# Earlier start and finer double-buffered loading for the one-hot tables built in `prepare()`, with matching changes in `destinations()` and the final layer's step loop

A Trainium2 kernel in Tile, reviewed for correctness before it was run.

## The reference

~~~python
import numpy as np
import jax
import jax.numpy as jnp
def _softmax(x, axis=-1):
    return jax.nn.softmax(x, axis=axis)
def _gelu(x):
    return jax.nn.gelu(x, approximate=True)
def _silu(x):
    return jax.nn.silu(x)
def _sigmoid(x):
    return jax.nn.sigmoid(x)
def _layernorm(x, axis=-1, eps=1e-05):
    m = jnp.mean(x, axis=axis, keepdims=True)
    v = jnp.var(x, axis=axis, keepdims=True)
    return (x - m) / jnp.sqrt(v + eps)
def _scatter_add(tgt, idx, src, axis=0):
    return tgt.at[idx].add(src)
def _segment_sum(src, seg, n):
    return jax.ops.segment_sum(src, seg, n)
kernel_name = 'mk_gnn_resnorm_d2_gnn_r16_d9120f'
def setup_inputs(seed: int=0):
    np.random.seed(seed)
    _w = jnp.asarray
    def _rec_inputs():
        import jax
        import jax.numpy as jnp
        _gk = jax.random.key(seed)
        x = -0.0003713 + 1 * jax.random.normal(jax.random.fold_in(_gk, 1), (6250, 256), jnp.float32)
        src = jax.random.randint(jax.random.fold_in(_gk, 2), (100000,), 0, 6250, jnp.int32)
        dst = jnp.minimum((6250 * jax.random.uniform(jax.random.fold_in(_gk, 3), (100000,)) ** 2.0).astype(jnp.int32), 99999)
        _o = jnp.argsort(dst, stable=True)
        src = src[_o]
        dst = dst[_o]
        edge_type_8 = jax.random.randint(jax.random.fold_in(_gk, 12), (100000,), 0, 8, jnp.int32)
        return (x, src, dst, edge_type_8)
    x, src, dst, edge_type_8 = _rec_inputs()
    def _L0_gnn_setup():
        import jax, jax.numpy as jnp
        import numpy as np
        N, E, D, R, L = (3125, 15625, 256, 8, 3)
        key = jax.random.key(seed)
        k = jax.random.split(key, 7)
        scale = 1.0 / np.sqrt(D)
        x = jax.random.normal(k[0], (N, D), dtype=jnp.float32)
        edge_index = jax.random.randint(k[1], (2, E), 0, N, dtype=jnp.int64)
        edge_type = jax.random.randint(k[2], (E,), 0, R, dtype=jnp.int64)
        W_rel = jax.random.normal(k[3], (L, R, D, D), dtype=jnp.float32) * scale
        W_root = jax.random.normal(k[4], (L, D, D), dtype=jnp.float32) * scale
        bias = jax.random.normal(k[5], (L, D), dtype=jnp.float32) * 0.02
        return {'x': x, 'edge_index': edge_index, 'edge_type': edge_type, 'W_rel': W_rel, 'W_root': W_root, 'bias': bias}
    _L0_gnn_all = _L0_gnn_setup()
    _L0_gnn_in = {k: v for k, v in _L0_gnn_all.items() if k in ('W_rel', 'W_root', 'bias')}
    del _L0_gnn_all
    def _L1_gnn_setup():
        import jax, jax.numpy as jnp
        import numpy as np
        N, IN_CH, HEADS, OUT_CH, E = (3125, 256, 4, 64, 50000)
        key = jax.random.key(seed)
        k1, k2, k3, k4, k5 = jax.random.split(key, 5)
        x = jax.random.normal(k1, (N, IN_CH), dtype=jnp.float32)
        edge_index = jax.random.randint(k2, (2, E), 0, N, dtype=jnp.int64)
        bw = float(np.sqrt(6.0 / (IN_CH + HEADS * OUT_CH)))
        ba = float(np.sqrt(6.0 / (HEADS + OUT_CH)))
        weight = jax.random.uniform(k3, (IN_CH, HEADS * OUT_CH), jnp.float32, -bw, bw)
        attn_l = jax.random.uniform(k4, (HEADS, OUT_CH), jnp.float32, -ba, ba)
        attn_r = jax.random.uniform(k5, (HEADS, OUT_CH), jnp.float32, -ba, ba)
        return {'x': x, 'edge_index': edge_index, 'weight': weight, 'attn_l': attn_l, 'attn_r': attn_r}
    _L1_gnn_all = _L1_gnn_setup()
    _L1_gnn_in = {k: v for k, v in _L1_gnn_all.items() if k in ('weight', 'attn_l', 'attn_r')}
    del _L1_gnn_all
    return {'x': x, 'src': src, 'dst': dst, 'edge_type_8': edge_type_8, 'L0_gnn_W_rel': _L0_gnn_in['W_rel'], 'L0_gnn_W_root': _L0_gnn_in['W_root'], 'L0_gnn_bias': _L0_gnn_in['bias'], 'L1_gnn_weight': _L1_gnn_in['weight'], 'L1_gnn_attn_l': _L1_gnn_in['attn_l'], 'L1_gnn_attn_r': _L1_gnn_in['attn_r']}
def reference(x, src, dst, edge_type_8, L0_gnn_W_rel, L0_gnn_W_root, L0_gnn_bias, L1_gnn_weight, L1_gnn_attn_l, L1_gnn_attn_r):
    import jax
    import jax.numpy as jnp
    def _L0_gnn_ref(x, edge_index, edge_type, W_rel, W_root, bias):
        import jax, jax.numpy as jnp
        import numpy as np
        N, E, D, R, L = (3125, 15625, 256, 8, 3)
        src, dst = (edge_index[0], edge_index[1])
        n_layers = W_rel.shape[0]
        for l in range(n_layers):
            xr = jnp.einsum('nd,rde->rne', x, W_rel[l])
            msg = xr[edge_type, src]
            agg = jax.ops.segment_sum(msg, dst, num_segments=x.shape[0])
            x = jax.nn.relu(agg + x @ W_root[l] + bias[l])
        return x
    def _L1_gnn_ref(x, edge_index, weight, attn_l, attn_r):
        import jax, jax.numpy as jnp
        import numpy as np
        N, IN_CH, HEADS, OUT_CH, E = (3125, 256, 4, 64, 50000)
        heads, out_ch = attn_l.shape
        n = x.shape[0]
        xt = jnp.matmul(x, weight).reshape(-1, heads, out_ch)
        row, col = (edge_index[0], edge_index[1])
        alpha_l = jnp.einsum('ehd,hd->eh', xt[row], attn_l)
        alpha_r = jnp.einsum('ehd,hd->eh', xt[col], attn_r)
        alpha = jax.nn.softmax(jax.nn.leaky_relu(alpha_l + alpha_r, 0.01), axis=1)
        tmp = jnp.einsum('nh,nhd->nd', alpha[:n], xt[col[:n]])
        out = jnp.broadcast_to(tmp[:, None, :], (n, heads, out_ch))
        return out.reshape(n, heads * out_ch)
    edge_index = jnp.stack([src, dst])
    x = _layernorm(x + _L0_gnn_ref(x, edge_index, edge_type_8, L0_gnn_W_rel, L0_gnn_W_root, L0_gnn_bias), axis=-1)
    x = _layernorm(x + _L1_gnn_ref(x, edge_index, L1_gnn_weight, L1_gnn_attn_l, L1_gnn_attn_r), axis=-1)
    return x
~~~

## The kernel before

This version passed the check below.

Parts that the change does not touch are left out, as marked.

~~~python
import math
from contextlib import ExitStack
from itertools import chain
import concourse.bass as bass
import concourse.tile as tile
from concourse import bass_isa, mybir
from concourse.bass import ds
from concourse.masks import make_identity
from concourse._compat import with_exitstack
F32 = mybir.dt.float32
I32 = mybir.dt.int32
BF16 = mybir.dt.bfloat16
F32R = mybir.dt.float32r
U8 = mybir.dt.uint8
F16 = mybir.dt.float16
AF = mybir.ActivationFunctionType
ALU = mybir.AluOpType
AX = mybir.AxisListType
PSUM = bass.MemoryType.PSUM
SP = mybir.EngineType.SP
DRAM = bass.MemoryType.DRAM
DVE = mybir.EngineType.DVE
P = 128
EPS = 1e-5
GT = 4
NS = (4, 3)
PAD = 32
MARGIN = 800
CHUNK = 64
HOTS = (128, 192, 192)
FIRST = 32
SELS = 6
LOWS = 3
NEAR = 450
DB = 32
PREP_AT, PICK_AT, OPEN = 144, 150, 7
PIECE = 6
WB = 32
STEP, SLACK, HOT_US, DENSE_US, TURN_US = 5.0, 3.0, 1.9, 0.432, 0.45
AHEAD = 4
ALL, BOTH, HEAD, HEAVY, MID, END = (0, 1, 2), (1, 2), (0,), (0, 3), (1,), (2,)
LEAD = 10
CALM = 8
BEFORE = 6
GWIN = 256
GK = 8
GCW = 512
class Plan:
    def __init__(self, N, E, R):
# ... lines 50 to 54 left out
        for c in range(self.CH * P // WB):
            f = min(1.0, (c + 1) * WB * P / E)
            step = 2.0 * N * f / E
            self.W.append(min(PAD, math.ceil(P * step + 5 * math.sqrt(P) * step + 2)))
        self.WMAX = max(self.W)
        self.THS = [self.skipped(h) for h in HOTS]
# ... lines 61 to 63 left out
        for c in range(max(HOTS) // CHUNK):
            a, b = (E * math.sqrt(n * CHUNK / N) for n in (c, c + 1))
            self.bands.append((max(0, math.floor((a - NEAR - P) / P)),
                               math.ceil((b + NEAR + P) / P)))
        self.TC = self.bands[-1][1]
        self.K1 = self.TC + -self.TC % GT
        mid = (self.T + self.TH) // 2
        self.TM = min(range(mid - 16, mid + 16),
# ... lines 72 to 76 left out
    def skipped(self, hot):
        t = 0
        while self.hot_high(t) < hot - 0.01:
            t += 1
        return t - t % GT
# ... lines 82 to 95 left out
    def rows_of(self, n):
        m = self.E * (math.sqrt((n + 1) / self.N) - math.sqrt(n / self.N))
        return math.ceil((m + 5.5 * math.sqrt(m)) / P)
    def high(self, t):
        return max(self.N * ((P * (t + 1) + MARGIN) / self.E) ** 2, 127.0)
    def low(self, t):
        low = self.N * (max(0.0, P * t - MARGIN) / self.E) ** 2 - 1.0
        return max(low, self.base + 1.0) if t >= self.TH else low
# ... lines 104 to 122 left out
):
    nc = tc.nc
    N, D = x.shape
    E = src.shape[0]
    L, R = w_rel.shape[0], w_rel.shape[1]
    H, DH = attn_l.shape
    KC = D // P
    pl = Plan(N, E, R)
    NT, T, CH, WMAX = pl.NT, pl.T, pl.CH, pl.WMAX
    LAST = N - (NT - 1) * P
    assert R * WMAX * KC <= 512 and E >= NT * P and NT <= P and NT % GT <= 1
    const = ctx.enter_context(tc.tile_pool(name="const", bufs=1))
    dram = ctx.enter_context(tc.tile_pool(name="dram", bufs=1, space=DRAM))
    xs = [x] + [dram.tile([N, D], F32, name=f"x{l}") for l in range(1, L)]
    xb = [dram.tile([N, 3 * D], BF16, name="xb0")] + [dram.tile([N + 1, 3 * D], BF16, name=f"xb{l}") for l in range(1, L)]
    flag = const.tile([1, 1], I32, name="flag")
# ... lines 139 to 143 left out
def fast(tc, const, pl, x, xs, xb, src, dst, edge_type, w_rel, w_root, bias, weight,
         attn_l, attn_r, out, flag):
    nc = tc.nc
    N, D = x.shape
    E = src.shape[0]
    L, R = w_rel.shape[0], w_rel.shape[1]
    H, DH = attn_l.shape
    KC = D // P
    NT, T, CH, WMAX = pl.NT, pl.T, pl.CH, pl.WMAX
    KR = KC * R
    with ExitStack() as top:
        tab = top.enter_context(tc.tile_pool(name="tab", bufs=1))
        ident = tab.tile([P, P], F32, name="ident")
        idx = tab.tile([P, CH * P], I32, name="idx")
        key = tab.tile([P, CH * P], BF16, name="key")
        pos = tab.tile([1, CH * P], I32, name="pos")
        iota_p = tab.tile([P, 1], F32, name="iota_p")
        eps = tab.tile([P, 1], F32, name="eps")
        bias_b = tab.tile([P, L, D], F32, name="bias_b")
        w1x = tab.tile([P, KC, D + 2 * H], F32, name="w1x")
        altab = tab.tile([P, NT, H], F32, name="altab")
        al3 = tab.tile([P, 3, NT, H], BF16, name="al3")
        ga = tab.tile([P, NT, H], F32, name="ga")
        hif = tab.tile([P, NT], F32, name="hif")
        dt = tab.tile([P, NT], F32, name="dt")
        yT0 = tab.tile([P, KC, P], F32, name="yT0")
        A = tab.tile([P, NT, CHUNK * R], U8, name="A")
        psi = top.enter_context(tc.tile_pool(name="psi", bufs=1, space=PSUM))
        iota = psi.tile([P, max(R * WMAX, NT * R)], F32, name="iota")
        hd = tab.tile([P, pl.TC], F32, name="hd")
        key1 = tab.tile([P, pl.K1 - pl.THS[-1]], BF16, name="key1")
        first = [t for _, g in pl.order(pl.THS[-1])[:BEFORE] for t in g]
        away = {t: n for n, t in enumerate(sorted(first))}
        idx1 = tab.tile([P, len(away)], I32, name="idx1")
        rel1 = tab.tile([P, len(away)], F32, name="rel1")
        iota16 = tab.tile([P, NT * R], F16, name="iota16")
        dram = top.enter_context(tc.tile_pool(name="lanes", bufs=1, space=DRAM))
        lane = dram.tile([NT * P], I32, name="lane")
        edges = dram.tile([2 * P * P], I32, name="edges")
        cnts = [dram.tile([P, NT * CHUNK * R], U8, name=f"cnts{c}")
                for c in range(max(HOTS) // CHUNK)]
        with tc.tile_pool(name="ps_p", bufs=2, space=PSUM) as ps_p:
            tables(tc, pl, ps_p, src, dst, edge_type, ident, idx, key, pos, iota, iota_p,
                   lane, edges, hd, key1, iota16, hif, dt, flag, R, H)
        y = dram.tile([NT * P, D], F32, name="y")
        hp = top.enter_context(tc.tile_pool(name="hp", bufs=1))
        with ExitStack() as s:
            wp = s.enter_context(tc.tile_pool(name="wp", bufs=1))
            sp = s.enter_context(tc.tile_pool(name="sp", bufs=1))
            xp = s.enter_context(tc.tile_pool(name="xp", bufs=3))
            ps_w = s.enter_context(tc.tile_pool(name="ps_w", bufs=6, space=PSUM))
            ps_d = s.enter_context(tc.tile_pool(name="ps_d", bufs=1, space=PSUM))
            mp = s.enter_context(tc.tile_pool(name="mp", bufs=7))
            op = s.enter_context(tc.tile_pool(name="op", bufs=AHEAD + 2))
            S = [sp.tile([P, KR, n * P + PAD], F32, name=f"S{f}") for f, n in enumerate(NS)]
            keep = {}
            hold = {j: sp.tile([P, D], F32, name=f"hold{j}") for j in sorted(pl.shared(pl.TM))}
# ... lines 201 to 205 left out
            def load_w(l):
                q = nc.sync if l else nc.scalar
                wr = wp.tile([P, KC, R, D], F32, name="wr")
                wo = wp.tile([P, KC, D], F32, name="wo")
# ... lines 210 to 234 left out
def tables(tc, pl, ps_t, src, dst, edge_type, ident, idx, key, pos, iota, iota_p, lane, edges, hd,
           key1, iota16, hif, dt, flag, R, H):
    nc = tc.nc
    E, NT, T, CH, WMAX = pl.E, pl.NT, pl.T, pl.CH, pl.WMAX
    TF = E // P
    with tc.tile_pool(name="prep", bufs=1) as prep:
        make_identity(nc, ident)
        row = prep.tile([P, iota.shape[1]], F32, name="row")
# ... lines 243 to 246 left out
        tn = prep.tile([P, CH], F32, name="tn")
# ... lines 248 to 252 left out
        for i, (a, eng) in enumerate(((src, nc.sync), (dst, nc.scalar), (edge_type, nc.sync))):
            r = prep.tile([P, CH, P], I32, name=f"raw{i}")
# ... lines 255 to 267 left out
            flt.append(prep.tile([P, CH, P], F32, name=f"flt{i}"))
# ... lines 269 to 272 left out
        def turned(o, f, c0, c1):
            pt = ps_t.tile([P, 4 * P], F32, name="pt")
# ... lines 275 to 280 left out
        wm = prep.tile([P, CH], F32, name="wm")
# ... lines 282 to 284 left out
        wn = prep.tile([P, CH], F32, name="wn")
        nc.vector.tensor_scalar(wn, wm, 1.0, None, op0=ALU.add)
        lim = float(pl.N) / float(E) ** 2
        most = prep.tile([P, CH], F32, name="most")
# ... lines 289 to 292 left out
        least = prep.tile([P, CH], F32, name="least")
# ... lines 294 to 298 left out
        lo = prep.tile([P, CH], F32, name="lo")
        lo2 = prep.tile([P, CH], F32, name="lo2")
        base = prep.tile([P, CH], F32, name="base")
        nc.vector.tensor_scalar(base, tn, float(pl.TH) - 0.5, float(pl.base), op0=ALU.is_gt, op1=ALU.mult)
        hi = prep.tile([P, CH], F32, name="hi")
        posf = prep.tile([P, CH], F32, name="posf")
        qt = prep.tile([P, CH], F32, name="qt")
        at = prep.tile([P, CH], F32, name="at")
# ... lines 307 to 312 left out
        def place(o, c0, c1):
# ... lines 314 to 318 left out
            if m0 < m1 and c0 <= m0 < c1:
                up = prep.tile([P, 1], F32, name="up")
                m = prep.tile([P, 1], F32, name="m")
# ... lines 322 to 326 left out
        for c0, c1 in parts:
# ... lines 328 to 341 left out
            pr = ps_t.tile([P, 4 * P], F32, name="pt")
# ... lines 343 to 346 left out
        ph = ps_t.tile([P, 4 * P], F32, name="pt")
# ... lines 348 to 351 left out
        masked = prep.tile([P, 64], F32, name="masked")
# ... lines 353 to 360 left out
        hn_i = prep.tile([P, NT], I32, name="hn_i")
        nc.vector.tensor_scalar(hn_i, idx[:, :NT], 7, None, op0=ALU.arith_shift_right)
        nc.vector.tensor_copy(hif, hn_i)
        hi_i = prep.tile([P, 2, P], I32, name="hi_i")
        pk = prep.tile([P, 2, P], F32, name="pk")
        pl_f = prep.tile([P, 2, P], F32, name="pl_f")
        tail = prep.tile([P, 2, P], F32, name="tail")
        lane_f = prep.tile([P, 2, P], F32, name="lane_f")
# ... lines 369 to 392 left out
        lane_i = prep.tile([P, P], I32, name="lane_i")
# ... lines 394 to 396 left out
        a = prep.tile([P, CH], F32, name="a")
        b = prep.tile([P, CH], F32, name="b")
        bad = prep.tile([P, CH], F32, name="bad")
# ... lines 400 to 426 left out
        tot = prep.tile([P, 1], F32, name="tot")
        one = prep.tile([P, P], F32, name="one")
        nc.vector.memset(one, 1.0)
        nc.vector.tensor_reduce(tot, bad, AX.X, ALU.add)
        pf = ps_t.tile([P, 4 * P], F32, name="pt")
        nc.tensor.matmul(pf[:, 0:1], one, tot, start=True, stop=True)
        nc.vector.tensor_copy(flag, pf[0:1, 0:1])
def fold_weights(tc, mp, w1x, weight, attn_l, attn_r):
    nc = tc.nc
    D = weight.shape[0]
    H, DH = attn_l.shape
    KC = D // P
    nc.sync.dma_start(w1x[:, :, :D], weight.rearrange("(k p) e -> p k e", p=P))
    for i, a in enumerate((attn_r, attn_l)):
        t = mp.tile([P, GT, 3 * D], BF16, name="msg").rearrange("p q d -> p (q d)").bitcast(
# ... lines 442 to 449 left out
def layer(tc, pl, l, final, groups, ready, S, hold, A, hd, key1, edges, cnts, flag, idx, key, pos, iota,
          iota16, ident, load_w, bias_b, x, xs, xb, eps, w1x, altab, y, att, apart, keep, mp, op, xp, hp, ps_w, ps_d, H):
    nc = tc.nc
    N, D = x.shape
    KC = D // P
    R = S[0].shape[1] // KC
    NT = pl.NT
    LAST = N - (NT - 1) * P
    NG = len(groups)
    table = xs[l]
    TH, HOT = pl.THS[l], HOTS[l]
# ... lines 461 to 472 left out
    def onehot(i, groups=groups, TH=TH, HOT=HOT, ahead=False):
        g = groups[i][1]
        w = R * pl.W[g[0] // WB]
        if ahead or split(i):
            oh = op.tile([P, GT, R * pl.WMAX], BF16, name="oh")
# ... lines 478 to 493 left out
    def gather(i):
        g = groups[i][1]
        msg = mp.tile([P, GT, 3 * D], BF16, name="msg")
# ... lines 497 to 511 left out
    def rearranged(ts):
        for a in range(0, len(ts), 64):
            n = min(len(ts), a + 64) - a
            o = idx[:, ts[a]:ts[a] + n]
            t = xp.tile([P, 2 * P], F32, name="moved", tag="xin", bufs=3)
# ... lines 517 to 523 left out
    def sources(i, groups=groups):
        g = groups[i][1]
        so = xp.tile([P, KC, P], F32, name="so", tag="xT", bufs=4).rearrange(
# ... lines 527 to 532 left out
    def matrices(i, so, oh, groups=groups):
# ... lines 534 to 536 left out
        for q in range(0, len(g), 2):
            pb = ps_w.tile([P, 512], F32, name="pw")
# ... lines 539 to 542 left out
            m = xp.tile([P, D], F32, name="m", tag="xres", bufs=2).bitcast(BF16)
# ... lines 544 to 546 left out
    def windows(i, msg, oh):
# ... lines 548 to 553 left out
        for n, (q, t) in enumerate(reversed(list(enumerate(g)))):
            if n % nb == 0:
                pb = ps_w.tile([P, 512], F32, name="pw")
# ... lines 557 to 570 left out
    def add(i, wins, vals):
        f, g = groups[i]
        n = NS[f]
        W = pl.W[g[0] // WB]
# ... lines 575 to 587 left out
    def load_rows(j):
        n = rows(j)
        t = xp.tile([P, D], F32, name="xin", bufs=3)
# ... lines 591 to 595 left out
    def load_residual(j):
        n = rows(j)
        t = xres[j] = xp.tile([P, D], F32, name="xres", tag="xres", bufs=2)
# ... lines 599 to 601 left out
    def turn(t, xT=None):
        pt = ps_w.tile([P, 512], F32, name="pw")
        for k in range(KC):
            nc.tensor.transpose(pt[:, k * P:(k + 1) * P], t[:, k * P:(k + 1) * P], ident)
        if xT is None:
            xT = xp.tile([P, KC, P], F32, name="xT", bufs=4)
# ... lines 608 to 618 left out
    def dense(f, j, xT):
        pd = ps_d.tile([P, 512], F32, name="pd")
# ... lines 621 to 646 left out
    def finish(f, j, pd):
# ... lines 648 to 653 left out
        if not final:
            hb = xp.tile([P, 3, D], BF16, name="hb", tag="yt", bufs=2)
            h = xp.tile([P, D], F32, name="h", bufs=2)
            rest = xp.tile([P, D], F32, name="hr", tag="xres", bufs=2)
# ... lines 658 to 672 left out
        z = xp.tile([P, D], F32, name="h", bufs=2)
        nc.vector.tensor_tensor(z, pd[:, :D], bias_b[:, l], ALU.add)
        nc.vector.scalar_tensor_tensor(z, z, 0.0, xres.pop(j), op0=ALU.max, op1=ALU.add)
        st = xp.tile([P, 6], F32, name="st")
        mv = xp.tile([P, 2], F32, name="mv")
        rs = xp.tile([P, 1], F32, name="rs")
# ... lines 679 to 683 left out
        yt = xp.tile([P, D], F32, name="yt", tag="yt", bufs=2)
# ... lines 685 to 687 left out
    def logits(j, yt):
# ... lines 689 to 695 left out
        pt = ps_w.tile([P, 512], F32, name="pw")
# ... lines 697 to 701 left out
        if j == 0:
            keep["vd"] = xp.tile([P, H], F32, name="vd", bufs=1)
# ... lines 704 to 712 left out
    def thirds(o, v):
        n = v.shape[0]
        r = xp.tile([P, H], F32, name="third", bufs=1)
# ... lines 716 to 719 left out
    def buffer(k, dtype, cols):
        return hp.tile([P, cols], dtype, name=f"u{k}", tag=f"u{k}")
    def build():
        B = 2
# ... lines 724 to 755 left out
    def lists():
        M = CHUNK + 1
        CUT = 20
        room = hp.tile([P, 4096], BF16, name="u3", tag="u3")
# ... lines 760 to 767 left out
        one = hp.tile([P, 1], BF16, name="one")
        wrong = hp.tile([1, 2], F32, name="wrong")
        more = hp.tile([P, P], I32, name="more")
# ... lines 771 to 778 left out
        for chunk in chunks:
            LO, HI = pl.bands[chunk]
            for t0 in range(LO, HI, CUT):
# ... lines 782 to 788 left out
                pc = ps_w.tile([P, 512], F32, name="pw")
# ... lines 790 to 824 left out
        fl = [hp.tile([P, len(ts)], F32, name=f"fl{i}") for i in range(3)]
# ... lines 826 to 857 left out
    def count(chunk, pace=BOTH):
# ... lines 859 to 861 left out
        G = 1 if chunk else 2
# ... lines 863 to 868 left out
        pt = ps_w.tile([P, 512], F32, name="pw")
# ... lines 870 to 881 left out
        LOW = 4
        pairs = [(n, i) for n in nodes for i in range(rows_[n])]
        lows, made = {}, []
        work = hp.tile([P, 4096], BF16, name="u2", tag="u2")
        most = hp.tile([P, max(1, len(many))], F32, name="most")
# ... lines 887 to 893 left out
        for m in range(len(pairs) + SELS - 2):
# ... lines 895 to 907 left out
            if m >= SELS - 2:
                n, i, low, oh = made.pop(0)
                if i == 0:
                    pc = ps_w.tile([P, 512], F32, name="pw")
# ... lines 912 to 926 left out
        over = hp.tile([P, 2], F32, name="over")
        nc.vector.tensor_reduce(over[:, 0:1], most, AX.X, ALU.max)
        nc.vector.tensor_scalar(over[:, 1:2], over[:, 0:1], 255.5, None, op0=ALU.is_gt)
        ones = hp.tile([P, 1], F32, name="ones")
        nc.vector.memset(ones, 1.0)
        pc = ps_w.tile([P, 512], F32, name="pw")
# ... lines 933 to 935 left out
    def products(l):
        B = GT
        C = CHUNK * R
# ... lines 939 to 956 left out
        def load(m):
# ... lines 958 to 960 left out
            t = ts[m] = mp.tile([P, GT, 3 * D], BF16, name="msg").rearrange(
# ... lines 962 to 983 left out
        def multiply(n, k):
            m, c = units[n]
            ph = ps_w.tile([P, 512], F32, name="pw")
# ... lines 987 to 1010 left out
        for n, (m, c) in enumerate(units):
            more = m + 1 < len(loads)
            yield HEAVY
            ph = multiply(n, 0)
            yield MID
            if c == 0 and more:
                load_counts(m + 1)
            if n + 1 < len(units):
# ... lines 1019 to 1023 left out
            yield MID
            if c == len(cs) - 2 and more:
                while not stored(m + 1):
                    yield HEAD
                load(m + 1)
            less = split_rows(m + 1) if c == len(cs) - 1 and more else None
            if less and keep["late"]():
                less = less()
            yield END
            add_up(n, 1, ph)
            if callable(less):
                less()
            if c == len(cs) - 1 and keep["layer"] == l and not keep["late"]():
                yield HEAD
        while not {3, 4} <= set(keep["cleared"][l]):
            yield HEAD
        for c in cs:
            j, at = divmod(c * CHUNK, P)
            for k in range(KC):
                o = cols(1, j)[:, k * R:(k + 1) * R, at:at + CHUNK]
                nc.vector.tensor_tensor(
                    o, o, sums[c][:, k].rearrange("p (n r) -> p r n", r=R), ALU.add)
        keep["summed"][l].append(True)
        yield HEAD
    al3, ga, hif, yT0, lane, dst, iota_p, dt = att
    pending, opn = [], []
    def destinations():
        DH, W = D // H, KC * P
        vd3, xt, s2, work, ohd = keep["more"]
        low, high = halves(A)
        while "vd" not in keep:
            yield
            yield
        yp = work[:, :H * (W + DB)]
        nc.vector.memset(yp, 0.0)
        for k in range(KC):
            nc.scalar.copy(
                yp.rearrange("p (h q) -> p h q", q=W + DB)[:, :, k * P:k * P + DB],
                yT0[:, k, :DB].unsqueeze(1).to_broadcast([P, H, DB]))
        thirds(vd3, keep["vd"])
        yield
        yield
        pz = ps_w.tile([P, 512], F32, name="pw")
# ... lines 1067 to 1071 left out
        yield
        nc.scalar.copy(xt, pz[:, :DH])
        yield
        half = (NT + 1) // 2
        for t0 in (0, half):
            while keep.get("high", 0) < min(t0 + half, NT):
                yield
                yield
            pb = ps_w.tile([P, 512], F32, name="pw")
            g = min(half, NT - t0)
            for u in range(g):
                nc.tensor.matmul(pb[:, u * 3 * H:(u + 1) * 3 * H], high[:, (t0 + u) * P:(t0 + u + 1) * P],
                                 vd3.rearrange("p c h -> p (c h)"), start=True, stop=True)
            yield
            nc.vector.tensor_reduce(
                s2[:, t0:t0 + g], pb[:, :g * 3 * H].rearrange("p (t c h) -> p t h c", c=3, h=H),
                AX.X, ALU.add)
            if t0 == 0:
                yield
        keep["s2"] = s2
        yield
        nc.vector.tensor_tensor(ohd, iota[:, :DB].unsqueeze(1).to_broadcast([P, NT, DB]),
                                dt.unsqueeze(2).to_broadcast([P, NT, DB]), ALU.is_equal)
        keep["ohd"] = True
    def prepare():
        low, high = halves(A)
        DH = D // H
        room, work = buffer(2, F32, 2048), buffer(3, F32, 2048)
        at = [0]
        def piece(n, dtype=F32):
            v = room[:, at[0]:at[0] + n]
            at[0] += n
            return v if dtype is F32 else v.bitcast(dtype)
        mask = piece(NT * OPEN).rearrange("p (t n) -> p t n", n=OPEN)
        v3 = piece(OPEN * 3 * H // 2, BF16).rearrange("p (n c h) -> p n c h", n=OPEN, c=3)
        vd3 = piece(3 * H // 2, BF16).rearrange("p (c h) -> p c h", c=3)
        xt, s2 = piece(DH), piece(NT * H).rearrange("p (t h) -> p t h", h=H)
        ohd = piece(NT * DB // 2, BF16).rearrange("p (t d) -> p t d", d=DB)
        keep["att"] = mask, v3, xt, ohd
        keep["more"] = vd3, xt, s2, work, ohd
        assert not any(left)
        B = 4
        parts = [range(a, min(a + B, NT)) for a in range(0, NT, B)]
        wide = [range(a, min(a + 2 * B, NT)) for a in range(0, NT, 2 * B)]
        def numbers(js, a):
            t = buffer(0, I32, GT * D)
            n = len(js) * P
            nc.sync.dma_start(t[:, :n], a[js[0] * P:js[0] * P + n].partition_broadcast(P))
            return js[0] * P, n, t
        def marks(o, first, n, t):
            for c in range(0, n, 512):
                g = min(512, n - c)
                nc.vector.tensor_scalar(o[:, first + c:first + c + g], t[:, c:c + g], iota_p, None,
                                        op0=ALU.is_equal)
        ints = {}
        for m in range(len(wide) + 3):
            if m >= 3:
                marks(low, *ints.pop(m - 3))
            if m < len(wide):
                ints[m] = numbers(wide[m], lane)
            yield
        while step[0] < PICK_AT:
            yield
        assert summed and not pending
        split3(nc, xp, al3.rearrange("p c j h -> p c (j h)"), altab.rearrange("p j h -> p (j h)"))
        ints[0] = numbers(wide[0], dst)
        for m, js in enumerate(parts):
            if m % 2 == 0:
                if m:
                    marks(high, *ints.pop(m // 2 - 1))
                    keep["high"] = js[0]
                if m // 2 + 1 < len(wide):
                    ints[m // 2 + 1] = numbers(wide[m // 2 + 1], dst)
            t = buffer(1, F32, GT * D)
            hot = t[:, :len(js) * NT].rearrange("p (a b) -> p a b", b=NT)
            nc.vector.tensor_tensor(
                hot, iota[:, :NT].unsqueeze(1).to_broadcast([P, len(js), NT]),
                hif[:, js[0]:js[-1] + 1].unsqueeze(2).to_broadcast([P, len(js), NT]),
                ALU.is_equal)
            todo = []
            for j0 in range(js[0], js[-1] + 1, 2):
                n = min(2, js[-1] + 1 - j0)
                pb = ps_w.tile([P, 512], F32, name="pw")
                for u in range(n):
                    for c in range(3):
                        nc.tensor.matmul(
                            pb[:, u * NT * H:(u + 1) * NT * H],
                            low[:, (j0 + u) * P:(j0 + u + 1) * P],
                            al3[:, c].rearrange("p j h -> p (j h)"),
                            start=(c == 0), stop=(c == 2))
                todo.append((j0, n, pb))
            yield
            for j0, n, pb in todo:
# ... lines 1165 to 1171 left out
            if m == len(parts) - 1:
                marks(high, *ints.pop(m // 2))
                keep["high"] = NT
            yield
        while "ohd" not in keep:
            yield
        nc.vector.tensor_tensor(ga, ga, keep["s2"], ALU.add)
        yield
    last = {}
    for (f, j), i in ready.items():
        if f == 0 or j not in late:
            last[j] = (i, f)
    fetch = {}
    for j, (i, f) in last.items():
        fetch.setdefault(max(0, i - 5), []).append(j)
    early = {}
    for j, (i, f) in last.items():
        early.setdefault(max(0, i - 2), []).append(j)
    held, turned, xTs = {}, [], {}
    ohs, sos, mats = keep.pop("next", None) or ([], {}, {})
    ohs += [onehot(i) for i in range(len(ohs), min(AHEAD, NG))]
    fin, log = [], []
    def jobs():
        yield from build()
        built.append(True)
        while tick[0] < FIRST:
            yield HEAD
        for m in range(len(xs)):
            for c in range(HOTS[m - 1] // CHUNK if m else 0, HOTS[m] // CHUNK):
                yield from count(c)
            yield from products(m)
        while True:
            yield ()
    def light():
        waits = keep.get("loaded")
        return (spent[0] < STEP * step[0] + SLACK or late_hot()
                or waits is not None and tick[0] - waits >= 3)
    def late_hot():
        return left[l] * 1.2 > last_step - step[0]
    def work(place, free=False):
        if step[0] >= NG - CALM and not final or partial(step[0]):
            return
        if place in want[0] and (want[0] != HEAVY or free or light()):
            n = sum(left)
            want[0] = next(job)
            if sum(left) < n:
                spent[0] += HOT_US
    def length(i):
        g = groups[i][1]
        w = R * pl.W[g[0] // WB] / 2400
        return len(g) * KC * (3 * max(0.026, w) * (1 + partial(i)) if split(i) else 4 * w)
    want, step, spent = keep["want"], [0], [12.0 if l else 0.0]
    keep["layer"], keep["late"] = l, late_hot
    last_step = ready[1, 0] - 6 - 4 * (l == 0)
    built = []
    if l == 0:
        keep["job"].append(jobs())
        keep["side"] = lists()
    job = keep["job"][0]
# ... lines 1231 to 1238 left out
    for i in range(NG + 5):
        ahead = final and i >= PREP_AT
        if ahead:
            next(prep, None)
        step[0] = i
        tick[0] += 1
        if l or i >= 4:
            next(keep["side"], None)
        spent[0] = max(spent[0], STEP * i)
        if l == 0 and keep.get("apart") or l == 1 and i > 1:
            for k in range(2):
                a = (pl.TM, pl.THS[-1])[k]
                if l == 0:
                    a = max(a, min(t for f, g in groups[:i] for t in g if f == k))
                b = keep["moved"][k]
                if b - a >= 64 or l and b > a:
                    keep["moved"][k] = max(a, b - 64)
                    rearranged(list(range(keep["moved"][k], b)))
                    break
        work(0)
        for j in sorted(fetch.get(i, []), reverse=True):
            held[j] = load_rows(j)
        if i < NG:
            msg = gather(i)
            vals = places(i)
        if i == NG - 3 and not final:
            g, h = pl.order(pl.THS[l + 1]), HOTS[l + 1]
            o = [onehot(n, g, pl.THS[l + 1], h, True) for n in range(2)]
            keep["next"] = o, {n: sources(n, g) for n in range(2)}, {}
        if i == NG - 2 and not final:
            o, so, m = keep["next"]
            m[0] = matrices(0, so.pop(0), o[0], pl.order(pl.THS[l + 1]))
        for f, j, pd in fin:
            closing.append(finish(f, j, pd))
        for _ in range(1 if i < NG else 3):
            close()
        if i + AHEAD < NG:
            ohs.append(onehot(i + AHEAD))
        if partial(i + 2):
            sos[i + 2] = sources(i + 2)
        for j, yt in [t for k, t in log if k <= i - 2]:
            closing.append(logits(j, yt))
            next(closing[-1], None)
        log = [(k, t) for k, t in log if k > i - 2]
# ... lines 1283 to 1285 left out
        if i == 1 and l:
            weights.append(load_w(l))
        if i < NG:
            wins = windows(i, msg, ohs.pop(0))
# ... lines 1290 to 1324 left out
def layernorm(nc, pool, o, z, n, eps, tag):
    st = pool.tile([P, n, 6], F32, name=f"st_{tag}")
    mv = pool.tile([P, n, 2], F32, name=f"mv_{tag}")
    rs = pool.tile([P, n], F32, name=f"rs_{tag}")
# ... lines 1329 to 1336 left out
def store(nc, out, o, j0, g):
    N = out.shape[0]
    NT = (N + P - 1) // P
# ... lines 1340 to 1346 left out
def softmax(nc, a, s, m, g, H):
# ... lines 1348 to 1353 left out
    nc.vector.tensor_tensor(a, a, m.unsqueeze(2).to_broadcast([P, g, H]), ALU.mult)
def halves(A):
    v = A.rearrange("p j s -> p (j s)").bitcast(BF16)
    n = v.shape[1] // 2
    return v[:, n:], v[:, :n]
def split3(nc, pool, o, v):
    r = pool.tile(list(v.shape), F32, name="rest", bufs=1)
# ... lines 1361 to 1365 left out
def attention(tc, pl, opn, A, ga, att, ident, eps, y, out, H):
    nc = tc.nc
    NT = pl.NT
    D = y.shape[1]
    DH = D // H
    NL = len(opn)
# ... lines 1372 to 1375 left out
    G = 7
# ... lines 1377 to 1379 left out
    with ExitStack() as s:
        q1 = s.enter_context(tc.tile_pool(name="q1", bufs=1))
        q2 = s.enter_context(tc.tile_pool(name="q2", bufs=2))
        q3 = s.enter_context(tc.tile_pool(name="q3", bufs=len(parts)))
        ps_2 = s.enter_context(tc.tile_pool(name="ps_2", bufs=5, space=PSUM))
        ps_3 = s.enter_context(tc.tile_pool(name="ps_3", bufs=2, space=PSUM))
        ygs = []
        for js in parts:
            t = q3.tile([P, G, D], F32, name="yg")
# ... lines 1389 to 1391 left out
        sc = q1.tile([P, NT, H], F32, name="sc")
        C = NL * 3 * H
        U = 512 // C
        for t0 in range(0, NT, U):
            g = min(U, NT - t0)
            pg = ps_2.tile([P, 512], F32, name="p2")
# ... lines 1398 to 1401 left out
            sel = q2.tile([P, U, NL, 3 * H], F32, name="sel")
# ... lines 1403 to 1409 left out
        a = q1.tile([P, NT, H], F32, name="a")
        m = q1.tile([P, NT], F32, name="m")
        softmax(nc, a, sc, m, NT, H)
        bn = q1.tile([P, NT, H, DB], F32, name="bn")
# ... lines 1414 to 1418 left out
        def weighted(c):
            js = parts[c]
            g = len(js)
            bt = q2.tile([P, G, P], F32, name="bt")
            for u0 in range(0, g, 4):
                n = min(4, g - u0)
                pb = ps_2.tile([P, 512], F32, name="p2")
# ... lines 1426 to 1429 left out
            po = pos[c] = ps_3.tile([P, 512], F32, name="p3")
# ... lines 1431 to 1439 left out
        def measured(js, z):
            g = len(js)
            st = q2.tile([P, G, 6], F32, name="st")
            mv = q2.tile([P, G, 2], F32, name="mv")
# ... lines 1444 to 1448 left out
        def rooted(js, mv):
            rs = q2.tile([P, G], F32, name="rs")
            nc.scalar.activation(rs[:, :len(js)], mv[:, :len(js), 1], AF.Sqrt, bias=eps)
            return rs
        def scaled(js, mv, rs):
            g = len(js)
            nb = q2.tile([P, G], F32, name="nb")
# ... lines 1456 to 1459 left out
        def normed(js, z, rs, nb):
            g = len(js)
            o = q2.tile([P, G, D], F32, name="o")
# ... lines 1463 to 1483 left out
def general(tc, x, src, dst, edge_type, w_rel, w_root, bias, weight, attn_l, attn_r, out):
    nc = tc.nc
    N, D = x.shape
    E = src.shape[0]
    L, R = w_rel.shape[0], w_rel.shape[1]
    H, DH = attn_l.shape
    KC = D // P
    NT = (N + P - 1) // P
    NP = NT * P
    EB = P * GK
    NB = (E + EB - 1) // EB
    NFB = E // EB
    TP = (E - NFB * EB) // GK
    assert TP * GK == E - NFB * EB
    LAST = N - (NT - 1) * P
    AW = NP + GWIN
    TW = D + H
    CW = GCW
    with ExitStack() as ctx:
        const = ctx.enter_context(tc.tile_pool(name="gconst", bufs=1))
        dram = ctx.enter_context(tc.tile_pool(name="gdram", bufs=1, space=DRAM))
        ident = const.tile([P, P], F32, name="gident")
        make_identity(nc, ident)
        iota = const.tile([P, GWIN], F32, name="giota")
        nc.gpsimd.iota(iota, pattern=[[1, GWIN]], base=0, channel_multiplier=0,
                       allow_small_or_imprecise_dtypes=True)
        eps = const.tile([P, 1], F32, name="geps")
        nc.vector.memset(eps, EPS)
        bias_sb = const.tile([P, L, KC], F32, name="gbias")
        with nc.allow_non_contiguous_dma("768 biases"):
            nc.scalar.dma_start(bias_sb, bias.rearrange("l (k p) -> p l k", p=P))
        xr = dram.tile([N * R, D], F32, name="xr")
        tab = dram.tile([N, TW], F32, name="gtab")
        tab_l = dram.tile([N, H], F32, name="gtab_l")
        agg_pool = ctx.enter_context(tc.tile_pool(name="aggp", bufs=1))
        agg = agg_pool.tile([P, KC, AW], F32, name="agg")
# ... lines 1520 to 1529 left out
        with ExitStack() as s:
            idxp = s.enter_context(tc.tile_pool(name="gidxp", bufs=1))
            wp = s.enter_context(tc.tile_pool(name="gw", bufs=1))
            p2 = s.enter_context(tc.tile_pool(name="gp2", bufs=2))
            ps_t = s.enter_context(tc.tile_pool(name="gps_t", bufs=2, space=PSUM))
            ps_m = s.enter_context(tc.tile_pool(name="gps_m", bufs=3, space=PSUM))
            ps_w = s.enter_context(tc.tile_pool(name="gps_w", bufs=2, space=PSUM))
            idx = idxp.tile([P, NB, GK], I32, name="gidx_t")
            rel = idxp.tile([P, NB, GK], F32, name="grel")
            lo_i = idxp.tile([P, NB], I32, name="glo_i")
            more_i = idxp.tile([P, NB], I32, name="gmore_i")
# ... lines 1541 to 1547 left out
            with tc.tile_pool(name="gprep", bufs=1) as prep:
                ty = prep.tile([P, NB, GK], I32, name="gty")
                dsti = prep.tile([P, NB, GK], I32, name="gdsti")
# ... lines 1551 to 1556 left out
                mm = prep.tile([P, 2, NB], F32, name="gmm")
                mx = prep.tile([P, 2, NB], F32, name="gmx")
                tmp = prep.tile([P, NB, GK], F32, name="gtmp")
# ... lines 1560 to 1577 left out
            def dense(l, wr, wo):
                for c in range((NP + CW - 1) // CW):
# ... lines 1580 to 1582 left out
                    xT = p2.tile([P, KC, CW], F32, name="gxT")
                    if l == 0:
                        xin = p2.tile([P, CW // P, D], F32, name="gxin")
                        load_x(xin, n0 // P, nt)
                        for t in range(nt):
                            pt = ps_t.tile([P, KC, P], F32, name="gpt")
# ... lines 1589 to 1595 left out
                    for o in range(KC):
                        pr = ps_m.tile([P, CW], F32, name="gpm")
# ... lines 1598 to 1601 left out
                    for t in range(nt):
                        j = n0 // P + t
                        rows = P if j < NT - 1 else LAST
                        st = p2.tile([P, R, D], F32, name="gst")
                        for q in range(R // 2):
                            pm = ps_m.tile([P, CW], F32, name="gpm")
# ... lines 1608 to 1616 left out
            def edges():
                with tc.For_i(0, NB) as b:
# ... lines 1619 to 1621 left out
                    ib = p2.tile([P, GK], I32, name="gib")
                    rb = p2.tile([P, GK], F32, name="grb")
                    nc.vector.tensor_copy(ib, idx[:, ds(b, 1), :].rearrange("p b k -> p (b k)"))
                    nc.vector.tensor_copy(rb, rel[:, ds(b, 1), :].rearrange("p b k -> p (b k)"))
                    msg = p2.tile([P, GK, D], F32, name="gmsg")
# ... lines 1627 to 1630 left out
                    with tc.For_i(0, more + 1) as i:
                        at = nc.s_assert_within(lo + i * GWIN, 0, NP - 1)
                        oh = p2.tile([P, GK, GWIN], F32, name="goh")
# ... lines 1634 to 1636 left out
                        pw = ps_w.tile([P, KC, GWIN], F32, name="gpw")
# ... lines 1638 to 1644 left out
            for l in range(L):
                wr = wp.tile([P, KC, R, D], F32, name="gwr")
                wo = wp.tile([P, KC, D], F32, name="gwo")
# ... lines 1648 to 1653 left out
        hold = ctx.enter_context(tc.tile_pool(name="ghold", bufs=1))
        q1 = ctx.enter_context(tc.tile_pool(name="gq1", bufs=1))
        q2 = ctx.enter_context(tc.tile_pool(name="gq2", bufs=2))
        ps_a = ctx.enter_context(tc.tile_pool(name="gps_a", bufs=2, space=PSUM))
        w_sb = hold.tile([P, KC, D], F32, name="gw_sb")
        nc.sync.dma_start(w_sb, weight.rearrange("(k p) e -> p k e", p=P))
        attn = hold.tile([P, 2, D], F32, name="gattn")
        for i, a in enumerate((attn_l, attn_r)):
            nc.sync.dma_start(attn[:, i], a.rearrange("h d -> (h d)").partition_broadcast(P))
        y = hold.tile([P, NT, D], F32, name="gy")
        gidx = hold.tile([P, 2, NT], I32, name="ggidx")
        for i, a in enumerate((src, dst)):
            ei = q1.tile([NT, P], I32, name="gei")
            ef = q1.tile([NT, P], F32, name="gef")
# ... lines 1668 to 1672 left out
            pe = ps_a.tile([P, NT], F32, name="gpe")
            nc.tensor.transpose(pe, ef, ident[:NT, :NT])
            nc.vector.tensor_copy(gidx[:, i], pe)
        for j in range(NT):
            rows = P if j < NT - 1 else LAST
            xin = q2.tile([P, 1, D], F32, name="gxin2")
            load_x(xin, j, 1)
            hT = q2.tile([P, KC, P], F32, name="ghT")
# ... lines 1681 to 1683 left out
            z = q2.tile([P, 1, D], F32, name="gz")
            ph = ps_a.tile([P, KC, P], F32, name="gph")
# ... lines 1686 to 1689 left out
            py = ps_a.tile([P, KC, P], F32, name="gph")
            for k in range(KC):
                nc.tensor.transpose(py[:, k], y[:, j, k * P:(k + 1) * P], ident)
            yT = q2.tile([P, KC, P], F32, name="gyT")
            nc.scalar.copy(yT, py)
            px = ps_a.tile([P, D], F32, name="gpx")
            for k in range(KC):
                nc.tensor.matmul(px, yT[:, k], w_sb[:, k], start=(k == 0), stop=(k == KC - 1))
            tb = q2.tile([P, TW], F32, name="gtb")
            nc.scalar.copy(tb[:, :D], px)
            pr = q2.tile([P, 2, D], F32, name="gpr")
            al = q2.tile([P, H], F32, name="gal")
# ... lines 1702 to 1708 left out
        for j in range(NT):
            gx = q2.tile([P, 1, TW], F32, name="ggx")
            ga = q2.tile([P, 1, H], F32, name="gga")
# ... lines 1712 to 1717 left out
            sc = q2.tile([P, 1, H], F32, name="gs")
            a = q2.tile([P, 1, H], F32, name="ga_")
            m = q2.tile([P, 1], F32, name="gm")
            nc.vector.tensor_tensor(sc, ga, gx[:, :, D:], ALU.add)
            softmax(nc, a, sc, m, 1, H)
            pd = q2.tile([P, 1, H, DH], F32, name="gpd")
            td = q2.tile([P, 1, DH], F32, name="gtd")
# ... lines 1725 to 1731 left out
            o = q2.tile([P, 1, D], F32, name="go")
            layernorm(nc, q2, o, pd.rearrange("p g h d -> p g (h d)"), 1, eps, "gb")
            store(nc, out, o, j, 1)
_INS = ["x", "src", "dst", "edge_type_8", "L0_gnn_W_rel", "L0_gnn_W_root", "L0_gnn_bias",
        "L1_gnn_weight", "L1_gnn_attn_l", "L1_gnn_attn_r"]
def kernel(**inputs):
# ... lines 1738 to 1743 left out
    for name in _INS:
        a = _np.ascontiguousarray(inputs[name])
        arrays[f"in_{name}_dram"] = a
        args.append(nc.dram_tensor(f"in_{name}_dram", a.shape, mybir.dt.from_np(a.dtype),
                                   kind="ExternalInput").ap())
    shape = inputs["x"].shape
    args.append(nc.dram_tensor("out_0_dram", shape, F32, kind="ExternalOutput").ap())
# ... lines 1751 to 1755 left out
~~~

## The change

The final layer builds two one-hot tables, `low` from `lane` and `high` from `dst`, inside the retired storage of `A`. The change loads the index rows in pieces of four node tiles into the two halves of a single `u0` buffer, so that one piece is fetched while the other is compared. `prepare()` may now be entered at step 143 and waits until the hot products are done, where it used to assert this. `destinations()` picks up its shared views only once `vd` exists, and `keep["high"]` advances after every four tiles.

~~~diff
--- before.py
+++ after.py
@@ -32,9 +32,9 @@
 SELS = 6
 LOWS = 3
 NEAR = 450
 DB = 32
-PREP_AT, PICK_AT, OPEN = 144, 150, 7
+PREP_AT, PICK_AT, OPEN = 143, 150, 7
 PIECE = 6
 WB = 32
 STEP, SLACK, HOT_US, DENSE_US, TURN_US = 5.0, 3.0, 1.9, 0.432, 0.45
 AHEAD = 4
@@ -1048,13 +1048,13 @@
     al3, ga, hif, yT0, lane, dst, iota_p, dt = att
     pending, opn = [], []
     def destinations():
         DH, W = D // H, KC * P
-        vd3, xt, s2, work, ohd = keep["more"]
-        low, high = halves(A)
         while "vd" not in keep:
             yield
             yield
+        vd3, xt, s2, work, ohd = keep["more"]
+        low, high = halves(A)
         yp = work[:, :H * (W + DB)]
         nc.vector.memset(yp, 0.0)
         for k in range(KC):
             nc.scalar.copy(
@@ -1094,8 +1094,29 @@
                                 dt.unsqueeze(2).to_broadcast([P, NT, DB]), ALU.is_equal)
         keep["ohd"] = True
     def prepare():
         low, high = halves(A)
+        B = 4
+        parts = [range(a, min(a + B, NT)) for a in range(0, NT, B)]
+        while any(left) or step[0] < PREP_AT:
+            yield
+        slots = buffer(0, I32, GT * D)
+        loads = [(js, a) for a in (lane, dst) for js in parts]
+        ints = []
+        def numbers():
+            if not loads:
+                return
+            js, a = loads.pop(0)
+            n = len(js) * P
+            t = slots[:, len(loads) % 2 * B * P:len(loads) % 2 * B * P + n]
+            nc.sync.dma_start(t, a[js[0] * P:js[0] * P + n].partition_broadcast(P))
+            ints.append((js[0] * P, n, t))
+        def mark(o):
+            at, n, t = ints.pop(0)
+            nc.vector.tensor_scalar(o[:, at:at + n], t, iota_p, None, op0=ALU.is_equal)
+            numbers()
+        numbers()
+        numbers()
         DH = D // H
         room, work = buffer(2, F32, 2048), buffer(3, F32, 2048)
         at = [0]
         def piece(n, dtype=F32):
@@ -1108,41 +1129,19 @@
         xt, s2 = piece(DH), piece(NT * H).rearrange("p (t h) -> p t h", h=H)
         ohd = piece(NT * DB // 2, BF16).rearrange("p (t d) -> p t d", d=DB)
         keep["att"] = mask, v3, xt, ohd
         keep["more"] = vd3, xt, s2, work, ohd
-        assert not any(left)
-        B = 4
-        parts = [range(a, min(a + B, NT)) for a in range(0, NT, B)]
-        wide = [range(a, min(a + 2 * B, NT)) for a in range(0, NT, 2 * B)]
-        def numbers(js, a):
-            t = buffer(0, I32, GT * D)
-            n = len(js) * P
-            nc.sync.dma_start(t[:, :n], a[js[0] * P:js[0] * P + n].partition_broadcast(P))
-            return js[0] * P, n, t
-        def marks(o, first, n, t):
-            for c in range(0, n, 512):
-                g = min(512, n - c)
-                nc.vector.tensor_scalar(o[:, first + c:first + c + g], t[:, c:c + g], iota_p, None,
-                                        op0=ALU.is_equal)
-        ints = {}
-        for m in range(len(wide) + 3):
-            if m >= 3:
-                marks(low, *ints.pop(m - 3))
-            if m < len(wide):
-                ints[m] = numbers(wide[m], lane)
+        yield
+        for _ in parts:
             yield
+            mark(low)
         while step[0] < PICK_AT:
             yield
         assert summed and not pending
         split3(nc, xp, al3.rearrange("p c j h -> p c (j h)"), altab.rearrange("p j h -> p (j h)"))
-        ints[0] = numbers(wide[0], dst)
         for m, js in enumerate(parts):
-            if m % 2 == 0:
-                if m:
-                    marks(high, *ints.pop(m // 2 - 1))
-                    keep["high"] = js[0]
-                if m // 2 + 1 < len(wide):
-                    ints[m // 2 + 1] = numbers(wide[m // 2 + 1], dst)
+            mark(high)
+            keep["high"] = js[-1] + 1
             t = buffer(1, F32, GT * D)
             hot = t[:, :len(js) * NT].rearrange("p (a b) -> p a b", b=NT)
             nc.vector.tensor_tensor(
                 hot, iota[:, :NT].unsqueeze(1).to_broadcast([P, len(js), NT]),
@@ -1168,11 +1167,8 @@
                     hot[:, j0 - js[0]:j0 - js[0] + n].unsqueeze(3).to_broadcast([P, n, NT, H]),
                     ALU.mult)
                 nc.vector.tensor_reduce(ga[:, j0:j0 + n], sel.rearrange("p a j h -> p a h j"),
                                         AX.X, ALU.add)
-            if m == len(parts) - 1:
-                marks(high, *ints.pop(m // 2))
-                keep["high"] = NT
             yield
         while "ohd" not in keep:
             yield
         nc.vector.tensor_tensor(ga, ga, keep["s2"], ALU.add)
@@ -1237,11 +1233,11 @@
             if next(c, True):
                 closing.remove(c)
     for i in range(NG + 5):
         ahead = final and i >= PREP_AT
+        step[0] = i
         if ahead:
             next(prep, None)
-        step[0] = i
         tick[0] += 1
         if l or i >= 4:
             next(keep["side"], None)
         spent[0] = max(spent[0], STEP * i)
~~~

## The check

The check is the build for the chip, then a run in the instruction-level simulator with its race detector on. The run must end, and the outputs must be finite and agree with the reference within bounds. The ways it can end:

A. it passes
B. a data race: two accesses to the same memory (SBUF, PSUM or DRAM) that nothing orders, a PSUM bank conflict among them
C. a semaphore race: a wait that different increments can meet, or an increment or clear that is not ordered with a wait and can change what the wait sees
D. deadlock or hang: instructions wait on each other for ever, whether the build finds the cycle, the simulator stops, or the run times out
E. NaN or inf turns up in an output or on the way
F. wrong values: finite, but they differ from the reference by more than the check allows
G. a read of memory that was never written or still holds another tile's data, or an access out of bounds
H. the build refuses the kernel: no space, an operand or instruction that the hardware rules do not allow, or a check of the builder such as low-precision accumulation
I. the chip stops the program with an error

## The review, before the run

**Counts.** N = 6250 gives NT = 49, so `parts` has 13 ranges: twelve of four tiles and one of a single tile. `loads` holds 26 entries, `lane` first and then `dst`. Two `numbers()` calls prime the queue. Each of the 26 `mark` calls consumes one entry and tries to add one, and `if not loads: return` ends it. After 13 `mark(low)` calls, `ints` holds exactly `dst` parts 0 and 1. In the second loop `mark(high)` number m therefore always gets `dst` part m. No pop meets an empty list and no entry is left over.

**Halves of `slots`.** The tile has GT·D = 1024 int32 columns, two halves of 512. The parity of `len(loads)` after the pop runs 25, 24, 23, …, so the halves alternate 1, 0, 1, 0. `mark` emits the DVE read of a half and then `numbers()` refills that same half. The framework tracks the read-before-overwrite and the DMA-before-compare inside one tile. The DMA in flight writes the other half. The last part uses 128 columns and ends at index 6272, inside both `lane` (NT·P) and `dst` (100000).

**Lifetime of `u0`.** `slots` now lives through the whole generator instead of being many short tiles. A later `u0` tile in the pick loop could have to wait for it. The visible pick code uses `u1`, `xp` and `ps_w`. No `mark` depends on the pick results, so even a hidden `u0` user would not close a cycle.

**Storage of `A`.** `halves(A)` gives 2 × 6272 bf16 columns, which is NT·P each, disjoint. The first write to `low` comes only after `while any(left) ...` has passed and after two more yields. The earlier version asserted `not any(left)` at step 144, and the job schedule does not depend on `prepare()`. The wait therefore ends by 144 at the latest. Any product reader of `low`'s half of `A` has been emitted by then, and tracked dependencies order the overwrite after it.

**`keep["high"]`.** It is set to `js[-1] + 1` right after `mark(high)` has been emitted for those tiles. `destinations()` needs 25 and then 49. It gets 28 at m = 6 and 49 at m = 12. Its matmuls come after the marks in program order.

**`keep["more"]`.** It is now read after `vd` appears. `vd` comes from tile 0's logits, late in the descending order, while `keep["more"]` is set at 143 or 144. No missing key is expected. `prepare` still waits for `ohd`, and `ohd` still waits only for `vd` and `high`, so the waits form no new circle.

**Numerics and layout.** The int32 indices are compared with `iota_p` and written as bf16 0 or 1, as before. The chunk stays at 512 columns. Python scoping is sound: `mark` has its own local `at`, and the list `at = [0]` serves only `piece`.

**Space and PSUM.** There is no new tag, no larger tile and no new PSUM bank. `pb` tiles are held across one yield as before.

**Least trusted place.** `assert summed and not pending` sits at the pick, and `step[0] = i` now precedes `next(prep, None)`. The low table takes 15 calls instead of 10. With one call per trip, the pick moves from 154 to 157 or 158, which is later and harmless for tiles closed before `PICK_AT`. If the hidden part of the loop makes a second call per trip, the pick could fall on the first call of trip 150, before that trip's `close()`. A logits generator begun in trip 149 might then still be in `pending`, and the build would stop. That needs `left` to be empty already at the start of 143 and a logits job at that very trip. Tiles finish only about once every three trips, so this is a minority case. It would be a build error, not bad data.

Chances: A 0.77, B 0.02, C 0.01, D 0.05, E 0.01, F 0.04, G 0.02, H 0.07, I 0.01.

Forecast: A

## The result

The version passed the check.

## An earlier try

An earlier version of this change deadlocked:

~~~text
DeadlockException: Deadlock detected!
Tile msg_37878 (needed by I-37881, InstDMACopy from kernel.py::508) is waiting for a slot of tag 'msg' (without tag= or offset=, a tile's tag is its name) of pool 'mp' (bufs=7); all of that tag's slots are held by msg_37309, msg_37391, msg_37461, msg_37532, msg_37627, msg_37690, msg_37771.
Tile u0_36943 (needed by I-36944, InstDMACopy from kernel.py::1118) is waiting for a slot of tag 'u0' (without tag= or offset=, a tile's tag is its name) of pool 'hp' (bufs=1); all of that tag's slots are held by u0_36941.
If the tiles on a line above must be live at the same time, raise bufs= for their tag or give some of them another tag.
  line 1748, in kernel: with tile.TileContext(nc) as tc:
~~~

From that version to this one:

~~~diff
--- before.py
+++ after.py
@@ -27,19 +27,19 @@
 PAD = 32
 MARGIN = 800
 CHUNK = 64
 HOTS = (128, 192, 192)
 FIRST = 32
 SELS = 6
 LOWS = 3
 NEAR = 450
 DB = 32
-PREP_AT, MARK_AT, PICK_AT, OPEN = 140, 144, 150, 7
+PREP_AT, PICK_AT, OPEN = 143, 150, 7
 PIECE = 6
 WB = 32
 STEP, SLACK, HOT_US, DENSE_US, TURN_US = 5.0, 3.0, 1.9, 0.432, 0.45
 AHEAD = 4
 ALL, BOTH, HEAD, HEAVY, MID, END = (0, 1, 2), (1, 2), (0,), (0, 3), (1,), (2,)
 LEAD = 10
 CALM = 8
 BEFORE = 6
 GWIN = 256
@@ -1043,23 +1043,23 @@
                 o = cols(1, j)[:, k * R:(k + 1) * R, at:at + CHUNK]
                 nc.vector.tensor_tensor(
                     o, o, sums[c][:, k].rearrange("p (n r) -> p r n", r=R), ALU.add)
         keep["summed"][l].append(True)
         yield HEAD
     al3, ga, hif, yT0, lane, dst, iota_p, dt = att
     pending, opn = [], []
     def destinations():
         DH, W = D // H, KC * P
-        vd3, xt, s2, work, ohd = keep["more"]
-        low, high = halves(A)
         while "vd" not in keep:
             yield
             yield
+        vd3, xt, s2, work, ohd = keep["more"]
+        low, high = halves(A)
         yp = work[:, :H * (W + DB)]
         nc.vector.memset(yp, 0.0)
         for k in range(KC):
             nc.scalar.copy(
                 yp.rearrange("p (h q) -> p h q", q=W + DB)[:, :, k * P:k * P + DB],
                 yT0[:, k, :DB].unsqueeze(1).to_broadcast([P, H, DB]))
         thirds(vd3, keep["vd"])
         yield
         yield
@@ -1089,65 +1089,64 @@
             if t0 == 0:
                 yield
         keep["s2"] = s2
         yield
         nc.vector.tensor_tensor(ohd, iota[:, :DB].unsqueeze(1).to_broadcast([P, NT, DB]),
                                 dt.unsqueeze(2).to_broadcast([P, NT, DB]), ALU.is_equal)
         keep["ohd"] = True
     def prepare():
         low, high = halves(A)
+        B = 4
+        parts = [range(a, min(a + B, NT)) for a in range(0, NT, B)]
+        while any(left) or step[0] < PREP_AT:
+            yield
+        slots = buffer(0, I32, GT * D)
+        loads = [(js, a) for a in (lane, dst) for js in parts]
+        ints = []
+        def numbers():
+            if not loads:
+                return
+            js, a = loads.pop(0)
+            n = len(js) * P
+            t = slots[:, len(loads) % 2 * B * P:len(loads) % 2 * B * P + n]
+            nc.sync.dma_start(t, a[js[0] * P:js[0] * P + n].partition_broadcast(P))
+            ints.append((js[0] * P, n, t))
+        def mark(o):
+            at, n, t = ints.pop(0)
+            nc.vector.tensor_scalar(o[:, at:at + n], t, iota_p, None, op0=ALU.is_equal)
+            numbers()
+        numbers()
+        numbers()
         DH = D // H
         room, work = buffer(2, F32, 2048), buffer(3, F32, 2048)
         at = [0]
         def piece(n, dtype=F32):
             v = room[:, at[0]:at[0] + n]
             at[0] += n
             return v if dtype is F32 else v.bitcast(dtype)
         mask = piece(NT * OPEN).rearrange("p (t n) -> p t n", n=OPEN)
         v3 = piece(OPEN * 3 * H // 2, BF16).rearrange("p (n c h) -> p n c h", n=OPEN, c=3)
         vd3 = piece(3 * H // 2, BF16).rearrange("p (c h) -> p c h", c=3)
         xt, s2 = piece(DH), piece(NT * H).rearrange("p (t h) -> p t h", h=H)
         ohd = piece(NT * DB // 2, BF16).rearrange("p (t d) -> p t d", d=DB)
         keep["att"] = mask, v3, xt, ohd
         keep["more"] = vd3, xt, s2, work, ohd
-        B = 4
-        parts = [range(a, min(a + B, NT)) for a in range(0, NT, B)]
-        wide = [range(a, min(a + 2 * B, NT)) for a in range(0, NT, 2 * B)]
-        def numbers(js, a):
-            t = buffer(0, I32, GT * D)
-            n = len(js) * P
-            nc.sync.dma_start(t[:, :n], a[js[0] * P:js[0] * P + n].partition_broadcast(P))
-            return js[0] * P, n, t
-        def marks(o, first, n, t):
-            for c in range(0, n, 512):
-                g = min(512, n - c)
-                nc.vector.tensor_scalar(o[:, first + c:first + c + g], t[:, c:c + g], iota_p, None,
-                                        op0=ALU.is_equal)
-        loads = [(js, a) for a in (lane, dst) for js in wide]
-        ints = [numbers(*loads.pop(0)) for _ in range(3)]
-        while any(left) or step[0] < MARK_AT:
+        yield
+        for _ in parts:
             yield
-        def mark(o):
-            marks(o, *ints.pop(0))
-            if loads:
-                ints.append(numbers(*loads.pop(0)))
-        for _ in wide:
             mark(low)
-            yield
-            yield
         while step[0] < PICK_AT:
             yield
         assert summed and not pending
         split3(nc, xp, al3.rearrange("p c j h -> p c (j h)"), altab.rearrange("p j h -> p (j h)"))
         for m, js in enumerate(parts):
-            if m % 2 == 1 or m == len(parts) - 1:
-                mark(high)
-                keep["high"] = js[-1] + 1
+            mark(high)
+            keep["high"] = js[-1] + 1
             t = buffer(1, F32, GT * D)
             hot = t[:, :len(js) * NT].rearrange("p (a b) -> p a b", b=NT)
             nc.vector.tensor_tensor(
                 hot, iota[:, :NT].unsqueeze(1).to_broadcast([P, len(js), NT]),
                 hif[:, js[0]:js[-1] + 1].unsqueeze(2).to_broadcast([P, len(js), NT]),
                 ALU.is_equal)
             todo = []
             for j0 in range(js[0], js[-1] + 1, 2):
                 n = min(2, js[-1] + 1 - j0)
@@ -1229,21 +1228,21 @@
     if final:
         nc.vector.memset(altab, 0.0)
     closing = []
     def close():
         for c in closing[:]:
             if next(c, True):
                 closing.remove(c)
     for i in range(NG + 5):
         ahead = final and i >= PREP_AT
+        step[0] = i
         if ahead:
             next(prep, None)
-        step[0] = i
         tick[0] += 1
         if l or i >= 4:
             next(keep["side"], None)
         spent[0] = max(spent[0], STEP * i)
         if l == 0 and keep.get("apart") or l == 1 and i > 1:
             for k in range(2):
                 a = (pl.TM, pl.THS[-1])[k]
                 if l == 0:
                     a = max(a, min(t for f, g in groups[:i] for t in g if f == k))
~~~

## Which parts matter

Each of these was run through the same check:

- the change without its part at lines 36 to 36 (from `PREP_AT, PICK_AT, OPEN = 144, 150, 7`) of the kernel before: passed the check

## Why

**One tile for all the loads.** `slots = buffer(0, I32, GT * D)` takes the single `u0` slot once for the whole of `prepare()`. Its 1024 columns are two halves of 512. `mark` emits its compare first and then calls `numbers()`, which refills the half just read. The read that the refill waits for therefore stands before it in the code, and Tile tracks that inside one tile.

**What the earlier try shows.** It called `numbers(*loads.pop(0)) for _ in range(3)`, and each call made a new `u0` tile in a pool with `bufs=1`. Counting lines puts `kernel.py::1118` at the load in its `numbers`. The numbers u0_36941 and u0_36943 leave room for one DMA between them, which fits two successive loads of those three.

The holder comes first in the code and the waiter next. The compare that frees the holder comes after both, beyond the `while any(left) or step[0] < MARK_AT` wait. The waiter thus needed something written after it. The other stuck line, msg_37878, waits on `mp`; how the two waits join runs through left-out lines.

A wait on later code is not always fatal. The version before the change made three `u0` tiles before its first `marks`, and it passed. There the first compare came on the fourth call. In the earlier try the wait on `MARK_AT` puts it at trip 144 at the earliest, at least four trips after the loads of trip 140.

**Load counts.** 49 tiles give 13 parts and 26 loads. Two loads are primed, and each of the 26 `mark` calls pops one and adds one until `if not loads`. The 13 `mark(low)` calls leave `dst` parts 0 and 1 queued, so `mark(high)` number m gets part m. Refilling before the compare would overwrite a half not yet read, and the compare would then see another part's numbers (not run).

**Storage of `A`.** `low` and `high` overlay `A`. Every `mark` follows `while any(left) or step[0] < PREP_AT`, so it follows the hot work counted in `left`, and tracked dependencies order the overwrite. The old assert held at the first call of trip 144, so the new wait ends by then. A mark emitted ahead of the last read of `A` could have put 0/1 values where counts were expected (not run).

**Shared names.** `keep["more"]` is now set only after that wait, so `destinations()` reads it after `vd` appears. A read left at the top could raise a missing key if that generator ran first (not run). `keep["high"]` follows its compare. The thresholds 25 and 49 are met at 28 (m = 6) and 49 (m = 12).

**Later pick.** With two calls per trip from 143, the first pick falls at call 15, trip 150, or one trip later if the new wait lasts until 144; before it was trip 150 too. `assert summed and not pending` runs while the kernel is built, so the pass shows it held.

**Not settled.** With `PREP_AT` left at 144 the version also passed, so that number is not what holds it up. Several other parts changed together after the deadlock: the single tile, the later loads, the pacing and the place of `step[0] = i`. No run separates them.

## On a chip

Two loads issued from `nc.sync` can be in flight into the two halves of one tile. The Trainium skill's page "DMA: Bandwidth & Descriptors" says that a wait on a semaphore shared by two such transfers can pass before the first has fully landed. The printed lines do not show which semaphores these loads get, and no run on a chip is shown.

## The review in hindsight

The forecast was right. The step that bears most on it, though no run singles it out, was counting the 26 loads against the 26 `mark` calls, together with the alternating halves: "`mark` emits the DVE read of a half and then `numbers()` refills that same half." That order puts the read that a refill waits for before it in the code, and the review read the order off the lines.

Its bound for the new wait, "ends by 144 at the latest", was soundly drawn from the old assert. The doubt it ranked highest, the `pending` assert if a second call per trip put the pick on the first call of trip 150, was a fair one, and the pass closes it for this build.

One step was thin. On the lifetime of `u0` it said "No `mark` depends on the pick results, so even a hidden `u0` user would not close a cycle." That looks at data alone. A second `u0` tile first written in the pick loop ahead of the last `mark(high)` would wait for that mark, which stands later in the code, and the earlier try shows that a wait of that shape on a one-slot tag can end in a deadlock. The build found no deadlock, but absence of a data dependence was not enough to close the suspicion. Comparing the waiter's place in the code with the place of the read that frees the slot would have been the better test.

## What to carry to other kernels

When a prefetch is moved earlier, list for each tile of a one-slot tag where its load stands and where the read that frees its predecessor stands. A load that needs a later read may pass in one schedule and deadlock in another, as the version before and the earlier try did. Splitting one tile into halves and refilling each right after its read makes each refill wait for a read that stands before it in the code; then check that loads and reads count out equal over all trips, and that no other tile of that tag is first written ahead of the last read.
